# Final 1x1 convolution of the last four images rewritten as a seven-product Winograd–Strassen block multiply, with extra residual buffers

A Trainium2 kernel in Tile, reviewed for correctness before it was run.

## The reference

~~~python
import numpy as np
import jax
import jax.numpy as jnp
def _softmax(x, axis=-1):
    return jax.nn.softmax(x, axis=axis)
def _gelu(x):
    return jax.nn.gelu(x, approximate=True)
def _silu(x):
    return jax.nn.silu(x)
def _sigmoid(x):
    return jax.nn.sigmoid(x)
def _layernorm(x, axis=-1, eps=1e-5):
    m = jnp.mean(x, axis=axis, keepdims=True)
    v = jnp.var(x, axis=axis, keepdims=True)
    return (x - m) / jnp.sqrt(v + eps)
def _scatter_add(tgt, idx, src, axis=0):
    return tgt.at[idx].add(src)
def _segment_sum(src, seg, n):
    return jax.ops.segment_sum(src, seg, n)
kernel_name = 'mk_conv_seq_d2_conv_nchw1024_16bafa'
def setup_inputs(seed: int = 0):
    np.random.seed(seed)
    _w = jnp.asarray
    def _rec_inputs():
        import jax
        import jax.numpy as jnp
        _gk = jax.random.key(seed)
        x = -0.0003929 + 0.9999 * jax.random.normal(jax.random.fold_in(_gk, 1), (16, 1024, 32, 32), jnp.float32)
        return x
    x = _rec_inputs()
    def _L0_conv_setup():
        import jax, jax.numpy as jnp
        import numpy as np
        B, CIN, H, W = (16, 1024, 32, 32)
        WIDTH = 256
        OUT = 1024
        HEADS = WIDTH // 8
        KS = 3
        def unfold3x3(x):
            xp = jnp.pad(x, ((0, 0), (0, 0), (1, 1), (1, 1)))
            h, w = (x.shape[2], x.shape[3])
            patches = [xp[:, :, i:i + h, j:j + w] for i in range(KS) for j in range(KS)]
            return jnp.stack(patches, axis=2)
        def bn(x, s, b):
            return x * s[None, :, None, None] + b[None, :, None, None]
        def conv1x1(x, w):
            return jnp.einsum('bchw,oc->bohw', x, w)
        def self_att(x, wq, bnq_s, bnq_b, wk, bnk_s, bnk_b, wv, bnv_s, bnv_b, pos_h, pos_w, bnatt_s, bnatt_b):
            b, c, h, w = x.shape
            d = c // HEADS
            q = jax.nn.relu(bn(conv1x1(x, wq), bnq_s, bnq_b))
            k = jax.nn.relu(bn(conv1x1(x, wk), bnk_s, bnk_b))
            v = bn(conv1x1(x, wv), bnv_s, bnv_b)
            unfold_k = unfold3x3(k)
            pos = (pos_h + pos_w).reshape(1, c, KS * KS, 1, 1)
            kp = (unfold_k + pos).reshape(b, HEADS, d, KS * KS, h, w)
            qh = q.reshape(b, HEADS, d, h, w)
            attn = jnp.einsum('bgdhw,bgdkhw->bgkhw', qh, kp)
            attn = jax.nn.softmax(attn, axis=2)
            v_unf = unfold3x3(v).reshape(b, HEADS, d, KS * KS, h, w)
            out = jnp.einsum('bgdkhw,bgkhw->bgdhw', v_unf, attn).reshape(b, c, h, w)
            return jax.nn.relu(bn(out, bnatt_s, bnatt_b))
        key = jax.random.key(seed)
        ks = jax.random.split(key, 16)
        f = lambda k, shp, scale: jax.random.normal(k, shp, dtype=jnp.float32) * scale
        inp = {'x': f(ks[0], (B, CIN, H, W), 1.0), 'w_conv1': f(ks[1], (WIDTH, CIN), 1.0 / np.sqrt(CIN)), 'bn1_s': jnp.ones((WIDTH,), jnp.float32), 'bn1_b': jnp.zeros((WIDTH,), jnp.float32), 'wq': f(ks[2], (WIDTH, WIDTH), 1.0 / np.sqrt(WIDTH)), 'bnq_s': jnp.ones((WIDTH,), jnp.float32), 'bnq_b': jnp.zeros((WIDTH,), jnp.float32), 'wk': f(ks[3], (WIDTH, WIDTH), 1.0 / np.sqrt(WIDTH)), 'bnk_s': jnp.ones((WIDTH,), jnp.float32), 'bnk_b': jnp.zeros((WIDTH,), jnp.float32), 'wv': f(ks[4], (WIDTH, WIDTH), 1.0 / np.sqrt(WIDTH)), 'bnv_s': jnp.ones((WIDTH,), jnp.float32), 'bnv_b': jnp.zeros((WIDTH,), jnp.float32), 'pos_h': f(ks[5], (WIDTH, KS, 1), 1.0), 'pos_w': f(ks[6], (WIDTH, 1, KS), 1.0), 'bnatt_s': jnp.ones((WIDTH,), jnp.float32), 'bnatt_b': jnp.zeros((WIDTH,), jnp.float32), 'w_conv3': f(ks[7], (OUT, WIDTH), 1.0 / np.sqrt(WIDTH)), 'bn3_s': jnp.ones((OUT,), jnp.float32), 'bn3_b': jnp.zeros((OUT,), jnp.float32)}
        return inp
    _L0_conv_all = _L0_conv_setup()
    _L0_conv_in = {k: v for k, v in _L0_conv_all.items() if k in ('w_conv1', 'bn1_s', 'bn1_b', 'wq', 'bnq_s', 'bnq_b', 'wk', 'bnk_s', 'bnk_b', 'wv', 'bnv_s', 'bnv_b', 'pos_h', 'pos_w', 'bnatt_s', 'bnatt_b', 'w_conv3', 'bn3_s', 'bn3_b', )}
    del _L0_conv_all
    def _L1_conv_setup():
        import jax, jax.numpy as jnp
        import numpy as np
        EPS = 1e-05
        def _conv(x, w, stride=1, padding=0):
            return jax.lax.conv_general_dilated(x, w, window_strides=(stride, stride), padding=((padding, padding), (padding, padding)), dimension_numbers=('NCHW', 'OIHW', 'NCHW'))
        def _bn(x, gamma, beta, mean, var):
            inv = gamma / jnp.sqrt(var + EPS)
            return x * inv[None, :, None, None] + (beta - mean * inv)[None, :, None, None]
        key = jax.random.key(seed)
        ks = jax.random.split(key, 16)
        B, Cin, H, W = (64, 1024, 28, 28)
        width, Cout = (256, 1024)
        d = {}
        d['x'] = jax.random.normal(ks[0], (B, Cin, H, W), jnp.float32)
        d['w1'] = jax.random.normal(ks[1], (width, Cin, 1, 1), jnp.float32) * 0.03
        d['w2'] = jax.random.normal(ks[2], (width, width, 3, 3), jnp.float32) * 0.02
        d['w3'] = jax.random.normal(ks[3], (Cout, width, 1, 1), jnp.float32) * 0.03
        for i, c in [(1, width), (2, width), (3, Cout)]:
            d[f'g{i}'] = jnp.ones((c,), jnp.float32)
            d[f'b{i}'] = jnp.zeros((c,), jnp.float32)
            d[f'm{i}'] = jax.random.normal(ks[4 + i], (c,), jnp.float32) * 0.1
            d[f'v{i}'] = jax.random.uniform(ks[8 + i], (c,), jnp.float32, 0.5, 1.5)
        return d
    _L1_conv_all = _L1_conv_setup()
    _L1_conv_in = {k: v for k, v in _L1_conv_all.items() if k in ('w1', 'w2', 'w3', 'g1', 'b1', 'm1', 'v1', 'g2', 'b2', 'm2', 'v2', 'g3', 'b3', 'm3', 'v3', )}
    del _L1_conv_all
    return {
        "x": x,
        "L0_conv_w_conv1": _L0_conv_in["w_conv1"],
        "L0_conv_bn1_s": _L0_conv_in["bn1_s"],
        "L0_conv_bn1_b": _L0_conv_in["bn1_b"],
        "L0_conv_wq": _L0_conv_in["wq"],
        "L0_conv_bnq_s": _L0_conv_in["bnq_s"],
        "L0_conv_bnq_b": _L0_conv_in["bnq_b"],
        "L0_conv_wk": _L0_conv_in["wk"],
        "L0_conv_bnk_s": _L0_conv_in["bnk_s"],
        "L0_conv_bnk_b": _L0_conv_in["bnk_b"],
        "L0_conv_wv": _L0_conv_in["wv"],
        "L0_conv_bnv_s": _L0_conv_in["bnv_s"],
        "L0_conv_bnv_b": _L0_conv_in["bnv_b"],
        "L0_conv_pos_h": _L0_conv_in["pos_h"],
        "L0_conv_pos_w": _L0_conv_in["pos_w"],
        "L0_conv_bnatt_s": _L0_conv_in["bnatt_s"],
        "L0_conv_bnatt_b": _L0_conv_in["bnatt_b"],
        "L0_conv_w_conv3": _L0_conv_in["w_conv3"],
        "L0_conv_bn3_s": _L0_conv_in["bn3_s"],
        "L0_conv_bn3_b": _L0_conv_in["bn3_b"],
        "L1_conv_w1": _L1_conv_in["w1"],
        "L1_conv_w2": _L1_conv_in["w2"],
        "L1_conv_w3": _L1_conv_in["w3"],
        "L1_conv_g1": _L1_conv_in["g1"],
        "L1_conv_b1": _L1_conv_in["b1"],
        "L1_conv_m1": _L1_conv_in["m1"],
        "L1_conv_v1": _L1_conv_in["v1"],
        "L1_conv_g2": _L1_conv_in["g2"],
        "L1_conv_b2": _L1_conv_in["b2"],
        "L1_conv_m2": _L1_conv_in["m2"],
        "L1_conv_v2": _L1_conv_in["v2"],
        "L1_conv_g3": _L1_conv_in["g3"],
        "L1_conv_b3": _L1_conv_in["b3"],
        "L1_conv_m3": _L1_conv_in["m3"],
        "L1_conv_v3": _L1_conv_in["v3"],
    }
def reference(x, L0_conv_w_conv1, L0_conv_bn1_s, L0_conv_bn1_b, L0_conv_wq, L0_conv_bnq_s, L0_conv_bnq_b, L0_conv_wk, L0_conv_bnk_s, L0_conv_bnk_b, L0_conv_wv, L0_conv_bnv_s, L0_conv_bnv_b, L0_conv_pos_h, L0_conv_pos_w, L0_conv_bnatt_s, L0_conv_bnatt_b, L0_conv_w_conv3, L0_conv_bn3_s, L0_conv_bn3_b, L1_conv_w1, L1_conv_w2, L1_conv_w3, L1_conv_g1, L1_conv_b1, L1_conv_m1, L1_conv_v1, L1_conv_g2, L1_conv_b2, L1_conv_m2, L1_conv_v2, L1_conv_g3, L1_conv_b3, L1_conv_m3, L1_conv_v3):
    import jax
    import jax.numpy as jnp
    def _L0_conv_ref(x, w_conv1, bn1_s, bn1_b, wq, bnq_s, bnq_b, wk, bnk_s, bnk_b, wv, bnv_s, bnv_b, pos_h, pos_w, bnatt_s, bnatt_b, w_conv3, bn3_s, bn3_b):
        import jax, jax.numpy as jnp
        import numpy as np
        B, CIN, H, W = (16, 1024, 32, 32)
        WIDTH = 256
        OUT = 1024
        HEADS = WIDTH // 8
        KS = 3
        def unfold3x3(x):
            xp = jnp.pad(x, ((0, 0), (0, 0), (1, 1), (1, 1)))
            h, w = (x.shape[2], x.shape[3])
            patches = [xp[:, :, i:i + h, j:j + w] for i in range(KS) for j in range(KS)]
            return jnp.stack(patches, axis=2)
        def bn(x, s, b):
            return x * s[None, :, None, None] + b[None, :, None, None]
        def conv1x1(x, w):
            return jnp.einsum('bchw,oc->bohw', x, w)
        def self_att(x, wq, bnq_s, bnq_b, wk, bnk_s, bnk_b, wv, bnv_s, bnv_b, pos_h, pos_w, bnatt_s, bnatt_b):
            b, c, h, w = x.shape
            d = c // HEADS
            q = jax.nn.relu(bn(conv1x1(x, wq), bnq_s, bnq_b))
            k = jax.nn.relu(bn(conv1x1(x, wk), bnk_s, bnk_b))
            v = bn(conv1x1(x, wv), bnv_s, bnv_b)
            unfold_k = unfold3x3(k)
            pos = (pos_h + pos_w).reshape(1, c, KS * KS, 1, 1)
            kp = (unfold_k + pos).reshape(b, HEADS, d, KS * KS, h, w)
            qh = q.reshape(b, HEADS, d, h, w)
            attn = jnp.einsum('bgdhw,bgdkhw->bgkhw', qh, kp)
            attn = jax.nn.softmax(attn, axis=2)
            v_unf = unfold3x3(v).reshape(b, HEADS, d, KS * KS, h, w)
            out = jnp.einsum('bgdkhw,bgkhw->bgdhw', v_unf, attn).reshape(b, c, h, w)
            return jax.nn.relu(bn(out, bnatt_s, bnatt_b))
        residual = x
        h = jax.nn.relu(bn(conv1x1(x, w_conv1), bn1_s, bn1_b))
        h = self_att(h, wq, bnq_s, bnq_b, wk, bnk_s, bnk_b, wv, bnv_s, bnv_b, pos_h, pos_w, bnatt_s, bnatt_b)
        h = bn(conv1x1(h, w_conv3), bn3_s, bn3_b)
        return jax.nn.relu(h + residual)
    def _L1_conv_ref(x, w1, w2, w3, g1, b1, m1, v1, g2, b2, m2, v2, g3, b3, m3, v3):
        import jax, jax.numpy as jnp
        import numpy as np
        EPS = 1e-05
        def _conv(x, w, stride=1, padding=0):
            return jax.lax.conv_general_dilated(x, w, window_strides=(stride, stride), padding=((padding, padding), (padding, padding)), dimension_numbers=('NCHW', 'OIHW', 'NCHW'))
        def _bn(x, gamma, beta, mean, var):
            inv = gamma / jnp.sqrt(var + EPS)
            return x * inv[None, :, None, None] + (beta - mean * inv)[None, :, None, None]
        out = jax.nn.relu(_bn(_conv(x, w1), g1, b1, m1, v1))
        out = jax.nn.relu(_bn(_conv(out, w2, stride=1, padding=1), g2, b2, m2, v2))
        out = _bn(_conv(out, w3), g3, b3, m3, v3)
        return jax.nn.relu(out + x)
    def _gn(v, G=32, eps=1e-5):
        B_, C_, H_, W_ = v.shape
        g = v.reshape(B_, G, C_ // G, H_, W_)
        m = jnp.mean(g, axis=(2, 3, 4), keepdims=True)
        s = jnp.var(g, axis=(2, 3, 4), keepdims=True)
        return ((g - m) / jnp.sqrt(s + eps)).reshape(v.shape)
    def _ln_c(v, eps=1e-6):
        m = jnp.mean(v, axis=1, keepdims=True)
        s = jnp.var(v, axis=1, keepdims=True)
        return (v - m) / jnp.sqrt(s + eps)
    def _ln_t(v, eps=1e-5):
        m = jnp.mean(v, axis=-1, keepdims=True)
        s = jnp.var(v, axis=-1, keepdims=True)
        return (v - m) / jnp.sqrt(s + eps)
    def _to_tokens(v):
        B_, C_, H_, W_ = v.shape
        return v.reshape(B_, C_, H_ * W_).transpose(0, 2, 1)
    def _from_tokens(t, like):
        B_, C_, H_, W_ = like.shape
        return t.transpose(0, 2, 1).reshape(B_, C_, H_, W_)
    x = _L0_conv_ref(x, L0_conv_w_conv1, L0_conv_bn1_s, L0_conv_bn1_b, L0_conv_wq, L0_conv_bnq_s, L0_conv_bnq_b, L0_conv_wk, L0_conv_bnk_s, L0_conv_bnk_b, L0_conv_wv, L0_conv_bnv_s, L0_conv_bnv_b, L0_conv_pos_h, L0_conv_pos_w, L0_conv_bnatt_s, L0_conv_bnatt_b, L0_conv_w_conv3, L0_conv_bn3_s, L0_conv_bn3_b)
    x = _L1_conv_ref(x, L1_conv_w1, L1_conv_w2, L1_conv_w3, L1_conv_g1, L1_conv_b1, L1_conv_m1, L1_conv_v1, L1_conv_g2, L1_conv_b2, L1_conv_m2, L1_conv_v2, L1_conv_g3, L1_conv_b3, L1_conv_m3, L1_conv_v3)
    return x
~~~

## The kernel before

This version passed the check below.

Parts that the change does not touch are left out, as marked.

~~~python
from contextlib import ExitStack
import concourse.bass as bass
import concourse.tile as tile
from concourse import mybir
from concourse._compat import with_exitstack
from concourse.ap import AP
F32 = mybir.dt.float32
AF = mybir.ActivationFunctionType
ALU = mybir.AluOpType
AX = mybir.AxisListType
P = 128
B, C, H, W = 16, 1024, 32, 32
HW = H * W
WID = 256
NC = C // P
NW = WID // P
HALF = HW // 2
HROWS = H // 2
KK = 9
HEAD_DIM = 8
EPS = 1e-5
RELU = AF.Relu
CHUNKS, RESULTS = 5, 4
NJ = 4
JROWS = H // NJ
JPIX = JROWS * W
PW = W + 2
HALO = (JROWS + 2) * PW
NPOS = 4
FIRST = 4
G = P // HEAD_DIM
NH = NW * G
NI = 6
NK = 4
TR = H // 4
TILES = TR * TR
VROWS = H + 4
VW = 36
PLACES = (26, 0, 9, 18, 27, 1)
LINES = 2 * (TR + 1) - 1
PART = LINES * TR
_PARAMS = [
# ... lines 43 to 54 left out
_COL = {}
_NPAR = 0
# ... lines 57 to 59 left out
_NBN = NW + NW + NC
@with_exitstack
def sa_bottleneck_kernel(ctx: ExitStack, tc: tile.TileContext, x, w1t, wqkvt, w3t, u1t, u2t, u3t, params, out):
    nc = tc.nc
    ctx.enter_context(tc.manual_schedule())
    const = ctx.enter_context(tc.tile_pool(name="const", bufs=1))
    wpool = ctx.enter_context(tc.tile_pool(name="wpool", bufs=5))
    xpool = ctx.enter_context(tc.tile_pool(name="xpool", bufs=CHUNKS))
    rpool = ctx.enter_context(tc.tile_pool(name="rpool", bufs=RESULTS))
    hpool = ctx.enter_context(tc.tile_pool(name="hpool", bufs=5))
    apool = ctx.enter_context(tc.tile_pool(name="apool", bufs=1))
    ppool = ctx.enter_context(tc.tile_pool(name="ppool", bufs=2))
    zpool = ctx.enter_context(tc.tile_pool(name="zpool", bufs=3))
    psum = ctx.enter_context(tc.tile_pool(name="psum", bufs=4, space=bass.MemoryType.PSUM))
    dram = ctx.enter_context(tc.tile_pool(name="dram", bufs=1, space=bass.MemoryType.DRAM))
    par = const.tile([P, _NPAR], F32, tag="par", name="par")
    nc.scalar.dma_start(par, params)
    uw = dram.tile([NI, 3, P, NW, 2, WID], F32, tag="uw", name="uw")
    ws = dram.tile([2, 2, P, NW, C // 2], F32, tag="ws", name="ws")
    COLUMNS = (1, 3, 2, 4, 0, 5)
    ROWS = ((1, 2), (3, 4), (0, 5))
# ... lines 81 to 91 left out
    def more_weights():
        if not queue:
            return
        key = name, of, half = queue.pop(0)
        t = wpool.tile([P, HW], F32, tag="w", name=f"{name}{half}_{of[0]}")
        src = source(name, half)
        n, k = src.shape[-1], 1
        for d in src.shape[1:-1]:
            k *= d
        view = t[:, : k * n].rearrange("p (c n) -> p c n", n=n)
        if len(src.shape) == 4:
            view = t.rearrange("p (m j o) -> p m j o", m=NW, j=2)
        if of[1] == 0 and name == "w1":
            for part in (slice(0, 1), slice(1, k)) if half == 0 else (slice(0, k),):
                nc.sync.dma_start(view[:, part], src[:, part])
        else:
            nc.sync.dma_start(view, src)
        pieces[key] = view
    def done_with(key):
        if last_use[key] == now[0]:
            more_weights()
    now = [0]
# ... lines 114 to 117 left out
    bn_inv = const.tile([P, _NBN], F32, tag="bn_inv", name="bn_inv")
    bn_sh = const.tile([P, _NBN], F32, tag="bn_sh", name="bn_sh")
    bn_a = const.tile([P, _NBN], F32, tag="bn_a", name="bn_a")
    bn_r = const.tile([P, _NBN], F32, tag="bn_r", name="bn_r")
    bn_t = const.tile([P, _NBN], F32, tag="bn_t", name="bn_t")
    def norms():
        nc.vector.tensor_scalar(bn_a, bn_block("L1_conv_v1"), EPS, None, ALU.add)
        nc.scalar.activation(bn_r, bn_a, AF.Sqrt)
        nc.vector.reciprocal(bn_t, bn_r)
        nc.vector.tensor_mul(bn_t, bn_t, bn_a)
        nc.vector.tensor_add(bn_t, bn_t, bn_r)
        nc.vector.tensor_scalar(bn_t, bn_t, 0.5, None, ALU.mult)
        nc.vector.reciprocal(bn_r, bn_t)
        nc.vector.tensor_mul(bn_inv, bn_r, bn_block("L1_conv_g1"))
        nc.vector.tensor_mul(bn_t, bn_inv, bn_block("L1_conv_m1"))
        nc.vector.tensor_sub(bn_sh, bn_block("L1_conv_b1"), bn_t)
    members = const.tile([P, G], F32, tag="members", name="members")
    nc.gpsimd.memset(members, 1.0)
    for base, sign in ((0, 1), (HEAD_DIM - 1, -1)):
        nc.gpsimd.affine_select(
            out=members,
            in_=members,
            compare_op=ALU.is_ge,
            fill=0.0,
            base=base,
            pattern=[[-sign * HEAD_DIM, G]],
            channel_multiplier=sign,
        )
    offsets = const.tile([P, NW, NPOS], F32, tag="offsets", name="offsets")
    pos = const.tile([P, NW, G, NPOS], F32, tag="pos", name="pos")
    def position_table():
        for n in range(NW):
            for half, name in enumerate(("L0_conv_pos_h", "L0_conv_pos_w")):
                nc.vector.tensor_tensor(
                    offsets[:, n, 2 * half : 2 * half + 2],
                    col(name, 3 * n, 2),
                    col(name, 3 * n + 2).to_broadcast([P, 2]),
                    ALU.subtract,
                )
            nc.vector.tensor_tensor(
                pos[:, n],
                members.unsqueeze(2).to_broadcast([P, G, NPOS]),
                offsets[:, n].unsqueeze(1).to_broadcast([P, G, NPOS]),
                ALU.mult,
            )
    kp = const.tile([P, NW, H + 2, PW], F32, tag="kp", name="kp")
    nc.gpsimd.memset(kp, 0.0)
    vh = const.tile([P, NW * VROWS, VW], F32, tag="vh", name="vh")
    scaled, scales = {}, []
    def load_scaled():
        rooms = vh.rearrange("p r w -> p (r w)"), hpool.tile([P, 2 * HW], F32, tag="h", name="scaled")
        for which, src in enumerate((w3t, u3t)):
            for half in range(2):
                at = rooms[which][:, half * HW :][:, :HW].rearrange("p (n o) -> p n o", n=NW)
                nc.gpsimd.dma_start(at, src.rearrange("(n p) o -> p n o", p=P)[:, :, halves(half)])
                scaled[which, half] = at
    def clear_hidden():
        nc.gpsimd.memset(vh, 0.0)
    def scale_rows():
        for which, scale in enumerate((col("L0_conv_bn3_s", 0, NC), bn_inv[:, 2 * NW : 2 * NW + NC])):
            row = dram.tile([P, NC], F32, tag=f"row{which}", name="row")
            nc.gpsimd.dma_start(row, scale)
            t = zpool.tile([P, HW], F32, tag="z", name="scales")
            nc.gpsimd.dma_start(t, AP(row.tensor, row.offset, [[0, P], [1, C]]))
            scales.append(t)
    def scale_weights():
        for which in range(2):
            scale = scales[which].rearrange("p (m o) -> p o m", o=NC)
            shape = [P, NW, NC // 2, P]
            for half in range(2):
                t = scaled[which, half].rearrange("p n (o m) -> p n o m", m=P)
                nc.vector.tensor_tensor(
                    t, t, scale[:, half * NC // 2 :][:, : NC // 2].unsqueeze(1).to_broadcast(shape), ALU.mult
                )
                nc.sync.dma_start(ws[which, half], scaled[which, half])
                yield 1.3
    taps = []
    def load_taps(m):
        n = 3 * WID
        tag, shape = (("e", [P, KK, JPIX]), ("bnv", [P, HEAD_DIM, HALO]))[m]
        t = apool.tile(shape, F32, tag=tag, name="g").rearrange("p a b -> p (a b)")
        g = [t[:, i * n : (i + 1) * n] for i in range(3)]
        for i in range(3):
            nc.gpsimd.dma_start(g[i], u2t[m * P : (m + 1) * P, i * n : (i + 1) * n])
        taps.append(g)
    def winograd_weights():
        n = 3 * WID
        first, second = (ppool.tile([P, 4 * HW], F32, tag="t", name="g") for _ in range(2))
        one, two, three = first[:, : 2 * HW], first[:, 2 * HW :], second[:, : 2 * HW]
        def sums(dst, a, s, t0, t1):
            nc.scalar.activation(t0, a[1], AF.Identity, scale=-1 / 6)
            nc.scalar.activation(t1, a[1], AF.Identity, scale=1 / 12)
            nc.vector.tensor_add(s, a[0], a[2])
            for to, op in zip(dst[1:3], (ALU.add, ALU.subtract)):
                nc.vector.scalar_tensor_tensor(to, s, -1 / 6, t0, ALU.mult, op)
            nc.vector.scalar_tensor_tensor(s, a[0], 0.25, a[2], ALU.mult, ALU.add)
            for to, op in zip(dst[3:5], (ALU.add, ALU.subtract)):
                nc.vector.scalar_tensor_tensor(to, s, 1 / 6, t1, ALU.mult, op)
            nc.scalar.activation(dst[0], a[0], AF.Identity, scale=0.25)
            if dst[5] is not None:
                nc.scalar.activation(dst[5], a[2], AF.Identity)
        def along(m, i, row):
            t = hpool.tile([P, 2 * HW], F32, tag="h", name="u")[:, : NI * WID]
            u = t.rearrange("p (j o) -> p j o", j=NI)
            small = three[:, 2 * n :].rearrange("p (j o) -> p j o", o=WID)
            sums(
                [u[:, COLUMNS.index(j)] for j in range(NI)],
                [row[:, j * WID : (j + 1) * WID] for j in range(3)],
                small[:, 0], small[:, 1], one[:, 2 * n : 2 * n + WID],
            )
            nc.sync.dma_start(uw[i, :, :, m].rearrange("k p j o -> p k (j o)"), t.rearrange("p (k n) -> p k n", k=3))
        for m, g in enumerate(taps):
            rows_ = [one[:, :n], one[:, n : 2 * n], two[:, :n], two[:, n : 2 * n], three[:, :n]]
            s, t = three[:, n : 2 * n], second[:, 2 * HW :]
            sums(rows_ + [None], g, s, t[:, :n], t[:, n : 2 * n])
            yield 6.0
            for i, row in enumerate(rows_ + [g[2]]):
                along(m, i, row)
                yield 3.0
    def inside(t, n):
        return t[:, n, 1 : 1 + H, 1 : 1 + W]
    def rows(ap):
        return ap.rearrange("p (r w) -> p r w", w=W)
    def halves(half):
        return slice(half * HALF, (half + 1) * HALF)
    loads, loaded, stored, live = [], {}, {}, [0]
    def more_loads():
        while loads and live[0] < CHUNKS + RESULTS - 1:
            kind, b, c = loads[0]
            spare = kind == "x" and b < 2 and c >= CHUNKS
            if live[0] >= CHUNKS and not (kind == "x" and b < 2):
                return
            if kind == "V":
                if forms.get((b, c[1] == 2), 0) < NK:
                    return
                src = form_room(b)[c[0], c[1]].rearrange("p k j e -> p (k j e)")
            elif kind == "r":
                if (b, c) not in stored:
                    return
                src = stored[b, c]
            else:
                src = x[b, c * P : (c + 1) * P, :]
            name = f"{kind}_{b}_{c}".translate(str.maketrans(" ,", "__", "()"))
            if spare:
                t = rpool.tile([P, HW], F32, tag="r", name=name)
            else:
                t = xpool.tile([P, NK * 2 * PART], F32, tag="x", name=name)
                t = t if kind == "V" else t[:, :HW]
            (nc.scalar if kind == "x" and b == 0 else nc.gpsimd).dma_start(t, src)
            loaded[loads.pop(0)] = t
            live[0] += 1
    def free():
        live[0] -= 1
        more_loads()
    def piece(name, half):
        return name, owner[now[0], name, half], half
    def reduce_part(c, ps, src, name, first=0, last=NC - 1):
        key = piece(name, c * 2 // NC)
        wt = pieces[key]
        for n in range(NW):
            for half in range(2):
                nc.tensor.matmul(
                    ps[n][:, halves(half)],
                    wt[:, c % (NC // 2), n * P : (n + 1) * P],
                    src[:, halves(half)],
                    start=(c == first),
                    stop=(c == last),
                )
        if c % (NC // 2) == NC // 2 - 1:
            done_with(key)
    def two_sums():
        return [psum.tile([P, HW], F32, tag="ps", name="ps") for _ in range(NW)]
    class Expand:
        def __init__(self, name, b, kind, shift):
            self.name, self.b, self.kind, self.shift = name, b, kind, shift
            self.ahead = {}
        def seed(self, o):
            ps = psum.tile([P, HW], F32, tag="ps", name="ps")
            nc.scalar.activation(ps, loaded.pop((self.kind, self.b, o)), AF.Identity)
            self.ahead[o] = ps
            live[0] -= 1
            more_loads()
        def products(self, o):
            key = piece(self.name, o * 2 // NC)
            for n in range(NW):
                for half in range(2):
                    nc.tensor.matmul(
                        self.ahead[o][:, halves(half)],
                        pieces[key][:, n, o % (NC // 2) * P :][:, :P],
                        self.src[:, n, halves(half)],
                        start=False,
                        stop=(n == NW - 1),
                        skip_group_check=True,
                    )
            if o % (NC // 2) == NC // 2 - 1:
                done_with(key)
        def result(self, o, to):
            t = rpool.tile([P, HW], F32, tag="r", name="result")
            ps, to_ = self.ahead.pop(o), t
            if self.kind == "s":
                ps, to_ = ps.rearrange("p (n j) -> p j n", j=4), t.rearrange("p (j n) -> p j n", j=4)
            else:
                ps, to_ = ps.rearrange("p (j n) -> p n j", j=4), t.rearrange("p (n j) -> p n j", j=4)
            if (self.kind, self.b, o) == ("r", B - 1, NC - 1):
                one, two = slice(0, JPIX // 2), slice(JPIX // 2, JPIX)
                nc.scalar.activation(to_[:, one], ps[:, one], RELU, bias=self.shift(o), scale=1.0)
                nc.vector.tensor_scalar(to_[:, two], ps[:, two], self.shift(o), 0.0, ALU.add, ALU.max)
                nc.scalar.dma_start(to[:, :HALF], t[:, :HALF])
                nc.sync.dma_start(to[:, HALF:], t[:, HALF:])
                return t
            nc.scalar.activation(to_, ps, RELU, bias=self.shift(o), scale=1.0)
            nc.gpsimd.dma_start(to, t)
            return t
    sums = {}
    def expand(name, b):
        if (name, b) not in sums:
            sums[name, b] = (
                Expand(name, b, "s", lambda o: col("L0_conv_bn3_b", o))
                if name == "w3"
                else Expand(name, b, "r", lambda o: bn_sh[:, 2 * NW + o : 2 * NW + o + 1])
            )
        return sums[name, b]
    hidden, projected, attended = {}, {}, {}
    GAP = 5.0
    CHUNK, RELAY, EXP, LATE = 3.43, 13.0, 2.0, 30.0
    def by_quarter(name, b, width, per):
        t = dram.tile([NJ, NW, P * per // HEAD_DIM, width], F32, tag=f"{name}{b}", name=name)
        return t.rearrange("j n c w -> n c j w"), t.rearrange("j n (g d) w -> (j n g) (d w)", d=per)
    def project(b):
        h = hidden.pop(b)
        def conv(which, n):
            ps = psum.tile([P, HW], F32, tag="ps", name="ps")
            name, at = ("wqk", which * WID) if which < 2 else ("wv", 0)
            key, at = piece(name, 0), at + n * P
            for m in range(NW):
                for half in range(2):
                    nc.tensor.matmul(
                        ps[:, halves(half)],
                        pieces[key][:, m, at : at + P],
                        h[:, m, halves(half)],
                        start=(m == 0),
                        stop=(m == NW - 1),
                    )
            if n == NW - 1 and which:
                done_with(key)
            return ps
        def norm(dst, src, name, n, func):
            nc.scalar.activation(
                dst, src, func,
                bias=col(f"L0_conv_{name}_b", n), scale=col(f"L0_conv_{name}_s", n),
            )
        def halo(name, which, func):
            room, backs[name] = by_quarter(name, b, HALO, HEAD_DIM)
            for n in range(NW):
                norm(inside(kp, n), rows(conv(which, n)), name, n, func)
                block = kp[:, n]
                nc.sync.dma_start(
                    room[n], AP(block.tensor, block.offset, [block.ap[0], [JROWS * PW, NJ], [1, HALO]])
                )
                yield CHUNK
        backs = relaid[b] = {}
        q = hpool.tile([P, NW, HW], F32, tag="h", name=f"q_{b}")
        room, backs["q"] = by_quarter("q", b, JPIX, HEAD_DIM)
        def positions():
            ps = psum.tile([P, HW], F32, tag="ps", name="ps")
            for half in range(2):
                for n in range(NW):
                    nc.tensor.matmul(
                        ps[n * G * NPOS : (n + 1) * G * NPOS, halves(half)],
                        pos[:, n].rearrange("p g t -> p (g t)"),
                        q[:, n, halves(half)],
                        start=True,
                        stop=True,
                    )
            by_offset = zpool.tile([P, HW], F32, tag="z", name="by_offset")
            nc.scalar.activation(by_offset, ps, AF.Identity)
            room, backs["pos"] = by_quarter("pos", b, JPIX, NPOS)
            by_offset = by_offset.rearrange("p (j w) -> p j w", j=NJ)
            for n in range(NW):
                nc.gpsimd.dma_start(room[n], by_offset[n * G * NPOS : (n + 1) * G * NPOS])
        k = halo("bnk", 1, RELU)
        yield next(k)
        for n in range(NW):
            norm(q[:, n, :], conv(0, n), "bnq", n, RELU)
            nc.gpsimd.dma_start(room[n], q[:, n, :].rearrange("p (j w) -> p j w", j=NJ))
            yield CHUNK
        yield next(k)
        positions()
        side.add(b)
        written.add(("qk", b))
        relay("qk", b)
        yield 2.5
        for n, cost in enumerate(halo("bnv", 2, AF.Identity)):
            if n:
                written.add(("v", b))
                relay("v", b)
            yield cost
    moves = []
    def more_moves(now):
        while moves and moves[0][0] <= now:
            moves.pop(0)[1]()
    relaid, written, room_for, come = {}, set(), {("qk", 0), ("v", 0)}, {}
    def relay(what, b):
        if not ((what, b) in written and (what, b) in room_for):
            return
        moved, backs = projected.setdefault(b, {}), relaid[b]
# ... lines 424 to 427 left out
        def move(name, tag, shape):
            t = apool.tile([P] + shape, F32, tag=tag, name=f"{tag}_{b}")
# ... lines 430 to 443 left out
    def logits(b):
        qc, kc = (projected[b][name] for name in ("q", "bnk"))
        e = apool.tile([P, KK, JPIX], F32, tag="e", name=f"e_{b}")
        t = ppool.tile([P, 2, HEAD_DIM, JPIX], F32, tag="t", name="prod")
# ... lines 448 to 469 left out
        def tree(op, to):
            t = zpool.tile([P, 4, JPIX], F32, tag="z", name="tree")
# ... lines 472 to 475 left out
        mx = apool.tile([P, JPIX], F32, tag="mx", name="mx")
# ... lines 477 to 491 left out
    def weighted(b):
        e, tree = weights_of.pop(b)
        vc = projected.pop(b)["bnv"]
        both = ppool.tile([P, 2, HEAD_DIM, JPIX], F32, tag="t", name="acc")
# ... lines 496 to 508 left out
        for k in range(1, KK):
            if k == FIRST:
                se = apool.tile([P, JPIX], F32, tag="mx", name="se")
# ... lines 512 to 525 left out
    def fetch_attended():
        b = next_fused[0]
        if b in summed and b not in attended and b not in relu_done:
            a = attended[b] = hpool.tile([P, NW, HW], F32, tag="h", name=f"a_{b}")
# ... lines 530 to 547 left out
    def form_room(b):
        b -= b % NK
        if b not in form_rooms:
            form_rooms[b] = dram.tile([NI, 3, P, NK, 2, PART], F32, tag=f"v{b}", name="v")
        return form_rooms[b]
    def transform(b, src):
        def scaled_sum(to, a, by, b):
            nc.vector.scalar_tensor_tensor(to, a, by, b, ALU.mult, ALU.add)
        def first_two(to, d):
# ... lines 557 to 570 left out
        t = ppool.tile([P, 4 * HW], F32, tag="t", name="form")[:, : NI * LINES * VW]
# ... lines 572 to 578 left out
        for make, two in pairs:
            v = [zpool.tile([P, HW], F32, tag="z", name="v")[:, : NI * PART] for _ in two]
# ... lines 581 to 592 left out
    def winograd_conv(b):
        ys = [hpool.tile([P, NW, HW], F32, tag="h", name=f"y_{b + k}") for k in range(NK)]
# ... lines 595 to 601 left out
        room = ppool.tile([P, 4 * HW], F32, tag="t", name="z")
        def products(i, two):
            if i not in acc:
                acc[i] = psum.tile([P, 2, NK, NW, TILES], F32, tag="ps", name="ps")
# ... lines 606 to 621 left out
        def pair(t):
            return t.rearrange("p (a n t) -> p a n t", a=2, t=TILES)
        def bank(i, at):
            return acc[i][:, at].rearrange("p k n t -> p (k n) t")
        def by_place(t):
            return t.rearrange("p (n j t) -> p j n t", j=4, t=TILES)
        def copied(i, of, by):
            t = of[i] = zpool.tile([P, HW], F32, tag="z", name="z")
            nc.scalar.activation(t, acc[i].rearrange("p a k n t -> p (a k n t)"), AF.Identity, scale=by)
        def scaled_sum(to, a, by, b):
            nc.vector.scalar_tensor_tensor(to, a, by, b, ALU.mult, ALU.add)
        def along(i):
# ... lines 634 to 682 left out
    hidden_one = {}
    def finish_winograd(b):
        y = hidden_one[b]
        for n in range(NW):
# ... lines 687 to 690 left out
    class Side:
        def __init__(self):
            self.tensor = self.vector = 8.0
            self.jobs, self.firsts, self.exp, self.ready = [], [], None, {}
            self.held = False
        def add(self, b):
            self.jobs.append({"b": b, "parts": attend(b), "needs": "qk", "at": 0.0})
        def first(self, parts, at, late):
            self.firsts.append({"parts": parts, "at": at, "late": late})
        def begins(self):
# ... lines 701 to 743 left out
        def run(self):
            while True:
                if self.exp and not self.held and self.exp[0] < self.tensor + 4.0:
                    self.fire()
                if self.begins()[1] >= self.tensor + 4.0:
                    return
                self.step()
        def passes(self, us, leave=True):
            self.tensor += us
            more_moves(self.tensor)
            if leave:
                self.run()
        def other(self, us):
            self.vector = max(self.vector, self.tensor) + us
        def finish(self, b):
            more_moves(1e6)
            while any(job["b"] == b for job in self.jobs):
                if self.exp and not self.firsts:
                    self.tensor = max(self.tensor, self.exp[0])
                    self.fire()
                self.step()
# ... lines 765 to 767 left out
        def until(self, us):
            self.tensor = max(self.tensor, us)
            self.run()
    side = Side()
    stages = []
    for text in (
        "P0 P1 P2 P3 F0 P4 F1 P5 P6 F2 P7 F3 C8 Q8 W0 V8 C9 U0 Q9 V9 U1 U2 U3",
# ... lines 775 to 777 left out
    ):
        for word in text.split():
            b, _, of = word[1:].partition(":")
            for letter in "CQV" if word[0] == "P" else word[0]:
                kind = {"C": "conv1", "Q": "qk", "V": "v", "F": "fused", "W": "wino", "U": "u3"}[letter]
                order = [int(o) for o in of] or list(range(NC))
                if kind == "fused" and stages and stages[-1][0] == "fused" and stages[-1][2][0] == 0:
                    order = order[NC // 2 :] + order[: NC // 2]
                stages.append((kind, int(b), order))
    def weights_of_stage(kind, b, of):
        if kind == "conv1":
            return [("w1", half) for half in range(2)]
        if kind == "qk":
            return [("wqk", 0)]
        if kind == "v":
            return [("wv", 0)]
        if kind == "fused":
            return [(name, half) for half in (of[0] * 2 // NC, of[-1] * 2 // NC) for name in ("w3", "u1")]
        if kind == "wino":
            return [(f"U{i}", part) for two in ROWS for part in range(3) for i in two]
        if kind == "u3":
            return [("u3", half) for half in sorted({o * 2 // NC for o in of})]
        return []
    owner, near = {}, {}
    for at, (kind, b, of) in enumerate(stages):
        for name, half in weights_of_stage(kind, b, of):
            before, whose = near.get((name, half), (-9, b))
            if at - before > (3 if name[1:] != "3" and name != "u1" or name == "u3" else 1):
                whose = (b, at)
                queue.append((name, whose, half))
            owner[at, name, half] = whose
            near[name, half] = at, whose
            last_use[name, whose, half] = at
        if kind == "wino":
            loads += [("V", b, (i, part)) for two in ROWS for part in range(3) for i in two]
        else:
            loads += [
                (what, b, c)
                for c in of
                for what in {"conv1": ["x"], "fused": ["s"], "u3": ["r"]}.get(kind, [])
            ]
    projections = {}
    def first_conv(b):
        ps = two_sums()
        for c in range(NC):
            reduce_part(c, ps, loaded.pop(("x", b, c)), "w1")
            free()
            if c == NC - 1:
                h = hidden[b] = hpool.tile([P, NW, HW], F32, tag="h", name=f"h_{b}")
                for n in range(NW):
                    nc.scalar.activation(
                        h[:, n, :], ps[n], RELU, bias=col("L0_conv_bn1_b", n), scale=col("L0_conv_bn1_s", n)
                    )
                if b == 2:
                    side.release()
            yield CHUNK
    def hidden_rows(n):
        return AP(vh.tensor, vh.offset + (n * VROWS + 1) * VW, [vh.ap[0], [9, 4], [VW, H], [1, TR]])
    DEFERRED = (13,)
    kept = {}
    sources = {}
    def fetch_hidden(b):
        src = ppool.tile([P, 4 * HW], F32, tag="t", name="hidden")[:, : NW * VROWS * VW]
        nc.sync.dma_start(src, kept[b])
        sources[b] = src.rearrange("p (r w) -> p r w", w=VW)
    def fetched(b):
# ... lines 844 to 846 left out
    def fused(b, of, then):
        side.finish(b)
        if b == B - 1:
            for c in DEFERRED:
                side.first(transform(c, sources[c]) if c in sources else fetched(c), 0.0, 0.0)
        fetch_attended()
        side.until(side.ready[b])
        finish_attended(b)
        conv3 = expand("w3", b)
        conv3.src = attended.pop(b)
        following = [(conv3, o) for o in of[2:]] + then
        done, ps = {}, None
        for at in range(NC + 1):
            if at < NC:
                o = of[at]
                conv3.products(o)
                room = stored[b, o] = dram.tile([P, HW], F32, tag=f"r{b}_{o}", name="r")
                done[o] = conv3.result(o, room)
                if at < len(following):
                    into, which = following[at]
                    into.seed(which)
                yield CHUNK
            if at:
                ps = ps or two_sums()
                reduce_part(of[at - 1], ps, done.pop(of[at - 1]), "u1", of[0], of[-1])
                if at == NC:
                    side.finish_firsts()
                    for n in range(NW):
                        nc.scalar.activation(
                            hidden_rows(n), ps[n].rearrange("p (j r c) -> p j r c", j=4, c=TR), RELU,
                            bias=bn_sh[:, n : n + 1], scale=bn_inv[:, n : n + 1],
                        )
                    if b in DEFERRED:
                        kept[b] = dram.tile([P, NW * VROWS * VW], F32, tag=f"h{b}", name="kept")
                        nc.sync.dma_start(kept[b], vh.rearrange("p r w -> p (r w)"))
                    else:
                        late = 0.0 if b % NK == NK - 1 else LATE
                        side.first(transform(b, vh), side.tensor + CHUNK + 6.0, side.tensor + late)
                yield CHUNK
    def last_sum(b, of, then):
        last = expand("u3", b)
        last.src = hidden_one[b]
        following = [(last, o) for o in of[2:]] + then
        for at, o in enumerate(of):
            last.products(o)
            if at < len(following):
                into, which = following[at]
                into.seed(which)
            last.result(o, out[b, o * P : (o + 1) * P, :])
            yield CHUNK
    def seeds(at):
        if at < len(stages):
            kind, b, of = stages[at]
            if kind in ("fused", "u3"):
                return [(expand("w3" if kind == "fused" else "u3", b), o) for o in of[:2]]
        return []
    hooks = {}
    def run(at):
        now[0] = at
        kind, b, of = stages[at]
        then = seeds(at + 1)
        for after in stages[at : at + 3]:
            if after[0] == "fused":
                next_fused[0] = after[1]
                break
        fetch_attended()
        if kind == "fused":
            parts, count = fused(b, of, then), 2 * NC
        elif kind == "u3":
            parts, count = last_sum(b, of, then), len(of)
        elif kind == "conv1":
            parts, count = first_conv(b), NC
        elif kind == "qk":
            parts, count = projections.setdefault(b, project(b)), 5
        elif kind == "v":
            parts, count = projections[b], 2
        else:
            side.finish_firsts()
            parts, count = winograd_conv(b), 18
        alone = kind not in ("fused", "u3")
        for part in range(count):
            if alone and then and part >= count - 2 and kind != "wino":
                into, which = then[part - count + 2]
                if which not in into.ahead:
                    into.seed(which)
            if made and (kind, part) in (("conv1", 4), ("u3", count - 2)):
                finish_winograd(made.pop(0))
            cost = next(parts)
            if part == 0 and kind == "fused" and stages[at + 1][0] == "fused":
                next_fused[0] = stages[at + 1][1]
            fetch_attended()
            side.passes(cost, leave=kind != "wino" or part < 10)
            if kind != "wino":
                for c in list(attended):
                    if side.ready[c] + 8 < side.tensor:
                        finish_attended(c)
            if (kind, b, part) in hooks:
                hooks[kind, b, part]()
        if kind == "wino":
            made.extend(range(b, b + NK))
            for into, which in then:
                into.seed(which)
    made = []
    def at_first():
        more_weights()
        more_loads()
        norms()
        for m in range(NW):
            load_taps(m)
        load_scaled()
        scale_rows()
        for _ in range(3):
            more_weights()
        position_table()
        side.first(winograd_weights(), 24.0, 0.0)
        side.first(scale_weights(), 24.0, 0.0)
        hooks["conv1", 2, 0] = clear_hidden
    at_first()
    for at in range(len(stages)):
        run(at)
def kernel(**inputs):
    import numpy as _np
    import concourse.bacc as _bacc
    import concourse.tile as _tile
    from concourse import mybir as _mybir
    from concourse.bass_utils import run_bass_kernel_spmd as _run
    a = {name: _np.asarray(v) for name, v in inputs.items()}
    def columns(v):
        v = v.reshape(-1, P, v.size // v.shape[0])
        return v.transpose(1, 0, 2).reshape(P, -1)
    layout = {
        "x": a["x"].reshape(B, C, HW),
# ... lines 979 to 981 left out
        "u1t": a["L1_conv_w1"].reshape(WID, C).T,
        "u2t": a["L1_conv_w2"].transpose(1, 2, 3, 0).reshape(WID, KK * WID),
        "u3t": a["L1_conv_w3"].reshape(C, WID).T,
        "params": _np.concatenate([columns(a[name]) for name, _ in _PARAMS], axis=1),
# ... lines 986 to 988 left out
    for name, v in layout.items():
        v = _np.ascontiguousarray(v)
        arrays[f"in_{name}_dram"] = v
        args.append(
            nc.dram_tensor(f"in_{name}_dram", v.shape, _mybir.dt.from_np(v.dtype), kind="ExternalInput").ap()
        )
    args.append(nc.dram_tensor("out_0_dram", (B, C, HW), _mybir.dt.float32, kind="ExternalOutput").ap())
# ... lines 996 to 1000 left out
~~~

## The change

For the last four images the closing 256-to-1024 convolution is done with seven half-size products per pair of output blocks instead of eight. The weight sums are formed once in the idle attention buffers, and each image's activation differences are formed while the previous image is multiplied. Partial products are shared in PSUM and added by VectorE onto the prefetched residual, which ScalarE then shifts, rectifies and reorders. Attention buffers that are no longer needed also serve as extra prefetch rooms, so the shorter tensor work is not held up by loads.

~~~diff
--- before.py
+++ after.py
@@ -243,10 +243,11 @@
     loads, loaded, stored, live = [], {}, {}, [0]
     def more_loads():
         while loads and live[0] < CHUNKS + RESULTS - 1:
             kind, b, c = loads[0]
+            late = kind == "r" and b >= B - NK
             spare = kind == "x" and b < 2 and c >= CHUNKS
-            if live[0] >= CHUNKS and not (kind == "x" and b < 2):
+            if live[0] >= CHUNKS and not (kind == "x" and b < 2) and not (late and late_rooms):
                 return
             if kind == "V":
                 if forms.get((b, c[1] == 2), 0) < NK:
                     return
@@ -257,16 +258,26 @@
                 src = stored[b, c]
             else:
                 src = x[b, c * P : (c + 1) * P, :]
             name = f"{kind}_{b}_{c}".translate(str.maketrans(" ,", "__", "()"))
-            if spare:
+            if late and live[0] >= CHUNKS:
+                t = late_of[loads[0]] = late_rooms.pop(0)
+                live[0] -= 1
+            elif spare:
                 t = rpool.tile([P, HW], F32, tag="r", name=name)
             else:
                 t = xpool.tile([P, NK * 2 * PART], F32, tag="x", name=name)
                 t = t if kind == "V" else t[:, :HW]
             (nc.scalar if kind == "x" and b == 0 else nc.gpsimd).dma_start(t, src)
             loaded[loads.pop(0)] = t
             live[0] += 1
+    late_rooms, late_of = [], {}
+    def free_late(key):
+        if key in late_of:
+            late_rooms.append(late_of.pop(key))
+        else:
+            live[0] -= 1
+        more_loads()
     def free():
         live[0] -= 1
         more_loads()
     def piece(name, half):
@@ -896,11 +907,128 @@
             yield CHUNK
     def seeds(at):
         if at < len(stages):
             kind, b, of = stages[at]
-            if kind in ("fused", "u3"):
+            if kind == "fused" or (kind == "u3" and b < B - NK):
                 return [(expand("w3" if kind == "fused" else "u3", b), o) for o in of[:2]]
         return []
+    blocks, changes = {}, {}
+    def late_weights():
+        s = apool.tile([P, KK, JPIX], F32, tag="e", name="s").rearrange("p a b -> p (a b)")[:, : 4 * HALF]
+        s = s.rearrange("p (s q o) -> p s q o", s=4, o=P)
+        at = [(kind, b) for kind, b, of in stages].index(("u3", B - NK))
+        for half in range(2):
+            a = pieces["u3", owner[at, "u3", half], half].rearrange("p n (q m o) -> p n m q o", m=2, o=P)
+            s1, s2, s3, s4 = (s[:, i, 2 * half : 2 * half + 2] for i in range(4))
+            a11, a12, a21, a22 = a[:, 0, 0], a[:, 1, 0], a[:, 0, 1], a[:, 1, 1]
+            nc.vector.tensor_tensor(s1, a21, a22, ALU.add)
+            nc.vector.tensor_tensor(s2, s1, a11, ALU.subtract)
+            nc.vector.tensor_tensor(s3, a11, a21, ALU.subtract)
+            nc.vector.tensor_tensor(s4, a12, s2, ALU.subtract)
+        blocks["s"] = s
+        rooms = [
+            apool.tile([P] + shape, F32, tag=tag, name=tag).rearrange("p d w -> p (d w)")
+            for tag, shape in (("bnv", [HEAD_DIM, HALO]), ("bnk", [HEAD_DIM, HALO]), ("qc", [HEAD_DIM, JPIX]),
+                               ("pc", [NPOS, JPIX]))
+        ]
+        rooms.append(kp.rearrange("p n r w -> p (n r w)"))
+        hidden_ = vh.rearrange("p r w -> p (r w)")
+        for k, t in enumerate(rooms[:3] + rooms[4:]):
+            changes[B - NK + k] = t[:, : 3 * HALF].rearrange("p (t w) -> p t w", t=3)
+        late_rooms.extend([rooms[0][:, 3 * HALF :][:, :HW], rooms[1][:, 3 * HALF :][:, :HW], rooms[3]])
+        late_rooms.extend([hidden_[:, :HW], hidden_[:, HW : 2 * HW]])
+    def change(b):
+        y, t = hidden_one[b], changes[b]
+        b11, b12, b21, b22 = (y[:, n, halves(half)] for n in range(2) for half in range(2))
+        t1, t2, t3 = (t[:, i] for i in range(3))
+        t4 = b12
+        nc.vector.tensor_tensor(t3, b22, b12, ALU.subtract)
+        yield
+        nc.vector.tensor_tensor(t1, b12, b11, ALU.subtract)
+        yield
+        nc.vector.tensor_tensor(t2, b22, t1, ALU.subtract)
+        yield
+        nc.vector.tensor_tensor(t4, b21, t2, ALU.subtract)
+        blocks[b] = {1: b11, 2: b21, 3: b22, 4: t4, 5: t1, 6: t2, 7: t3}
+        yield
+    class Pair:
+        def __init__(self, b, q):
+            self.b, self.q = b, q
+            self.first, self.second = (psum.tile([P, HW], F32, tag="ps", name="ps") for _ in range(2))
+            self.r = [loaded.pop(("r", b, 2 * q + m)) for m in range(2)]
+            nc.scalar.activation(self.second[:, HALF:], self.r[0][:, HALF:], AF.Identity)
+        def add(self, m, half, ps):
+            to = self.r[m][:, halves(half)]
+            nc.vector.tensor_tensor(to, ps, to, ALU.add)
+        def product(self, i):
+            bank = {1: (0, 0), 6: (0, 0), 5: (0, 0), 7: (0, 1), 4: (0, 1), 2: (1, 0), 3: (1, 1)}[i]
+            ps = (self.first, self.second)[bank[0]][:, halves(bank[1])]
+            a = pieces[piece("u3", self.q // 2)]
+            o = self.q % 2 * 2 * P
+            if i in (1, 2, 4):
+                w = {1: a[:, 0, o : o + P], 2: a[:, 1, o : o + P], 4: a[:, 1, o + P : o + 2 * P]}[i]
+            else:
+                w = blocks["s"][:, {5: 0, 6: 1, 7: 2, 3: 3}[i], self.q]
+            by = blocks[self.b][i] if i > 3 else hidden_one[self.b][:, i > 1, halves(i == 3)]
+            nc.tensor.matmul(ps, w, by, start=i in (1, 2, 7), stop=True, skip_group_check=True)
+            if i in (1, 2):
+                self.add(0, 0, ps)
+            elif i == 6:
+                self.add(1, 0, ps)
+            elif i == 5:
+                self.add(1, 1, ps)
+                self.add(0, 1, ps)
+            elif i == 7:
+                self.add(1, 1, ps)
+            elif i == 4:
+                self.add(1, 0, ps)
+            else:
+                nc.scalar.activation(self.r[0][:, HALF:], ps, AF.Identity)
+        def result(self, m):
+            o = 2 * self.q + m
+            t = rpool.tile([P, HW], F32, tag="r", name="result")
+            to = out[self.b, o * P : (o + 1) * P, :]
+            r_, t_ = self.r[m].rearrange("p (j n) -> p j n", j=4), t.rearrange("p (n j) -> p j n", j=4)
+            shift = bn_sh[:, 2 * NW + o : 2 * NW + o + 1]
+            if (self.b, o) == (B - 1, NC - 2):
+                one, two = slice(0, JPIX // 2), slice(JPIX // 2, JPIX)
+                nc.scalar.activation(t_[:, :, one], r_[:, :, one], RELU, bias=shift, scale=1.0)
+                nc.vector.tensor_scalar(t_[:, :, two], r_[:, :, two], shift, 0.0, ALU.add, ALU.max)
+                nc.scalar.dma_start(to[:, :HALF], t[:, :HALF])
+                nc.sync.dma_start(to[:, HALF:], t[:, HALF:])
+            else:
+                nc.scalar.activation(t_, r_, RELU, bias=shift, scale=1.0)
+                nc.gpsimd.dma_start(to, t)
+            free_late(("r", self.b, o))
+    def late_sums():
+        last_one, next_one = None, Pair(B - NK, 0)
+        next_one.product(1)
+        for b in range(B - NK, B):
+            steps = iter(())
+            for q in range(NC // 2):
+                this = next_one
+                if q == 0 and b < B - 1:
+                    finish_winograd(b + 1)
+                    steps = change(b + 1)
+                if last_one:
+                    last_one.product(5)
+                    for m in range(2):
+                        last_one.result(m)
+                end = (b, q) == (B - 1, NC // 2 - 1)
+                for i in (7, 6, 3, 5, 4) if end else (7, 2, 6, 3, 4) if last_one else (2, 3, 7, 6, 4):
+                    this.product(i)
+                if end:
+                    this.result(1)
+                    this.product(2)
+                    this.result(0)
+                else:
+                    for _ in range((0, 1, 2, 1)[q]):
+                        next(steps, None)
+                    next_one = Pair(*((b, q + 1) if q + 1 < NC // 2 else (b + 1, 0)))
+                    next_one.product(1)
+                last_one = this
+                yield 6.0
+    late = late_sums()
     hooks = {}
     def run(at):
         now[0] = at
         kind, b, of = stages[at]
@@ -911,8 +1039,10 @@
                 break
         fetch_attended()
         if kind == "fused":
             parts, count = fused(b, of, then), 2 * NC
+        elif kind == "u3" and b >= B - NK:
+            parts, count = late, NC // 2
         elif kind == "u3":
             parts, count = last_sum(b, of, then), len(of)
         elif kind == "conv1":
             parts, count = first_conv(b), NC
@@ -921,17 +1051,23 @@
         elif kind == "v":
             parts, count = projections[b], 2
         else:
             side.finish_firsts()
+            if b == B - NK:
+                late_weights()
             parts, count = winograd_conv(b), 18
         alone = kind not in ("fused", "u3")
         for part in range(count):
             if alone and then and part >= count - 2 and kind != "wino":
                 into, which = then[part - count + 2]
                 if which not in into.ahead:
                     into.seed(which)
-            if made and (kind, part) in (("conv1", 4), ("u3", count - 2)):
-                finish_winograd(made.pop(0))
+            if made and (kind, part) in (("conv1", 4), ("u3", count - 2)) and b < B - NK:
+                one = made.pop(0)
+                finish_winograd(one)
+                if one == B - NK:
+                    for _ in change(one):
+                        pass
             cost = next(parts)
             if part == 0 and kind == "fused" and stages[at + 1][0] == "fused":
                 next_fused[0] = stages[at + 1][1]
             fetch_attended()
~~~

## The check

The check is the build for the chip, then a run in the instruction-level simulator with its race detector on. The run must end, and the outputs must be finite and agree with the reference within bounds. The ways it can end:

A. it passes
B. a data race: two accesses to the same memory (SBUF, PSUM or DRAM) that nothing orders, a PSUM bank conflict among them
C. a semaphore race: a wait that different increments can meet, or an increment or clear that is not ordered with a wait and can change what the wait sees
D. deadlock or hang: instructions wait on each other for ever, whether the build finds the cycle, the simulator stops, or the run times out
E. NaN or inf turns up in an output or on the way
F. wrong values: finite, but they differ from the reference by more than the check allows
G. a read of memory that was never written or still holds another tile's data, or an access out of bounds
H. the build refuses the kernel: no space, an operand or instruction that the hardware rules do not allow, or a check of the builder such as low-precision accumulation
I. the chip stops the program with an error

## The review, before the run

**Algebra.** `a` is indexed [input half, output block], so `a12 = a[:, 1, 0]` and `a21 = a[:, 0, 1]` are right. S1 to S4 and T1 to T3 are the Winograd forms, and T4 has its sign turned (`b21 - t2`).
- C11 = P1+P2.
- C12 = P1+P6+P5+P3. Expanded, this gives A11·B12+A12·B22.
- C21 = P1+P6+P7+P4, which gives A21·B11+A22·B21.
- C22 = P1+P6+P5+P7.

The `add` calls produce exactly these sums. T4 overwrites `b12` after its last read, and no product uses B12 itself.

**PSUM.** The first tile's low bank takes P1 (start), then P6, then P5. Its high bank takes P7 (start), then P4. The second tile's low bank takes P2, and its high bank takes a ScalarE seed followed by P3 with `start=False`. The Trainium skill's PSUM page says a seeded accumulation works only where the written bits are set. Every matmul of `Pair` covers a full 128×512 bank, and `Expand` already relies on the same state. All three orders keep P1 before P6 before P5, P7 before P4, and P3's copy-back before P5's `add(0, 1)`.

**PSUM slots.** There are four two-bank tiles. A new `Pair` is built after `last_one` has finished P5 and its results, so only `this` and `next_one` hold tiles, four in all. Each VectorE add reads one PSUM operand.

**Step counts.** `change` yields four times and `(0, 1, 2, 1)` sums to four, so `blocks[b + 1]` exists before image b+1 needs products 4 to 7. `late_sums` yields 16 times, matching four stages of `NC // 2`. In the final pair, `result(1)` follows 6, 7, 5 and 4, and `result(0)` follows 2.

**Rooms.** `changes` needs 1536 floats: bnv and bnk hold 2720, qc 2048, kp 2312. The late rooms end at 2560 of 2720 in bnv and bnk. The pc room is exactly 1024, and vh gives 2048 of 2592. Image 15's attention and the transforms are issued before `late_weights()`, through `side.finish` and `side.finish_firsts()`. Tile orders the remaining accesses.

**Load accounting.** A late room leaves `live` unchanged. Otherwise a late load takes an xpool tile only while `live` is below 5. `free_late` undoes the matching case after the ScalarE read. In the last four `u3` stages the xpool tiles are freed in allocation order while loads remain.

**Layout.** `r` is stored as (j n). `result` writes r[j·256+n] to t[4n+j], the same mapping as before. The split tail covers n<128, which is the first 512 outputs.

**Places that rest on left-out lines.**
- `late_weights` needs the u3 pieces resident when the last `wino` stage begins. That holds only if an earlier u3 stage is within the retention gap.
- The tags `bnk`, `qc` and `pc` must already exist, because SBUF is nearly full.
- `hidden_one[...][:, i > 1, ...]` indexes with a bool, which acts as an integer.

**Least trusted.** `finish_winograd` is now guarded by `and b < B - NK` for both kinds of stage. The aim is to stop late u3 stages popping `made`, but the guard also skips `("conv1", 4)` for images 12 to 15. If image 4 or image 8 was finished during such a conv1 stage, its u3 stage would read y without its norm and relu. The pops would then shift by one. Image 12 might not be the one popped before its own stage, leaving `blocks[12]` missing. Two popping stages between the last wino and U12 would instead finish image 13 twice. hpool's five slots allow only one older image there beside four ys, which makes that unlikely. The stage list that decides the conv1 case is not visible. A shifted chain would most likely surface as a missing key during tracing, and the finely chosen product orders suggest the schedule was traced.

Chances: A 66, B 2, C 1, D 3, E 1, F 14, G 3, H 9, I 1.

Forecast: A

## The result

The version gave wrong values.

~~~text
output 0 (16, 1024, 32, 32): relative error 1.129e-01 (under 2e-2 is asked for); farthest at (4, 217, 18, 13): 1.0705469846725464 for 0.02077328786253929
~~~

## The repair

A later version passed the same check. Against the failing version:

~~~diff
--- before.py
+++ after.py
@@ -1055,19 +1055,19 @@
             if b == B - NK:
                 late_weights()
             parts, count = winograd_conv(b), 18
         alone = kind not in ("fused", "u3")
         for part in range(count):
             if alone and then and part >= count - 2 and kind != "wino":
                 into, which = then[part - count + 2]
                 if which not in into.ahead:
                     into.seed(which)
-            if made and (kind, part) in (("conv1", 4), ("u3", count - 2)) and b < B - NK:
+            if made and (kind, part) in (("conv1", 4), ("u3", count - 2)) and parts is not late:
                 one = made.pop(0)
                 finish_winograd(one)
                 if one == B - NK:
                     for _ in change(one):
                         pass
             cost = next(parts)
             if part == 0 and kind == "fused" and stages[at + 1][0] == "fused":
                 next_fused[0] = stages[at + 1][1]
             fetch_attended()
~~~

## Why

**The fault.** The failing version put `and b < B - NK` on the line that finishes Winograd images: `if made and (kind, part) in (("conv1", 4), ("u3", count - 2)) and b < B - NK:`. The aim is to stop the last four `u3` stages from popping `made`, because `late_sums` now calls `finish_winograd(b + 1)` itself. But `b` is the image of the running stage, and the line serves `conv1` stages too. In a `conv1` stage `b` is the image being convolved, which runs far ahead of the image being finished. With `B - NK` equal to 12, every `conv1` stage of images 12 to 15 lost its chance to pop.

**How `made` drains.** The printed schedule line ends `W0 V8 C9 U0 Q9 V9 U1 U2 U3`.
- `W0` ends with `made` holding 0 to 3.
- Part 4 of `C9` pops image 0, before `U0` reads it.
- Part 6 of `U0` pops 1, part 6 of `U1` pops 2, and part 6 of `U2` pops 3.
- `U3` finds the list empty.

So the `conv1` pop is what gets this group's first image ready, and the convolution is nine images ahead of it. The schedule lines after this one are left out. With about the same offset, image 4's pop belongs to a `conv1` stage of images 12 to 15, which the new guard skips.

**The wrong values.** If the later lines repeat this pattern and `U4` has eight parts, as `U0` has, it then starts on a `y` that `finish_winograd` has not touched. The first pop comes at part 6, ahead of that part's `next(parts)`. By then `last.products(o)` has run for six output blocks with the unfinished `y`. That pop takes image 4, so images 5, 6 and 7 slip in the same way, each finished at part 6 of its own stage. `U7` takes the pop for which `U3` had no use, so the list drains and nothing fails at build.

The body of `finish_winograd` is left out. In the reference, what stands between the 3x3 convolution and the last 1x1 one is the second norm and relu.

The message fits. The farthest point is `(4, 217, 18, 13)`, in image 4, and channel 217 lies in output block 1, one of the first six. The error is finite because `y` had been written, only not finished. No race is reported because the late finish stands after those reads in the code, and Tile keeps that order.

**The repair.** Its one changed condition replaces `b < B - NK` with `parts is not late`. `parts` is `late` only in the `u3` stages of images 12 to 15, so those still do not pop, while every `conv1` stage can pop again. Image 4 is finished before its sum. This cures the cause. The seven-product algebra, the PSUM seeding, the late rooms and the load counting were not changed and pass with it.

**Not settled.** Which `conv1` stage should have finished image 4, and whether images 5 to 11 were also wrong, is not shown: the message names one point and one total, and the later schedule lines are left out. The build did end, so `change` had run for image 12 before `late_sums` used its blocks.

## On a chip

Most likely yes: the chip would read the same unfinished `y` and give wrong outputs, and nothing in the code would make it raise an error, because the order of finishing and reading `y` is fixed when the Python code emits the instructions. This rests on the code; no chip run is shown.

## The review in hindsight

The review named the cause and still chose A. It wrote that the guard "also skips `("conv1", 4)` for images 12 to 15" and that image 4's "u3 stage would read y without its norm and relu", which is what the result bears out.

The step that went wrong is: "A shifted chain would most likely surface as a missing key during tracing, and the finely chosen product orders suggest the schedule was traced." It assumed, without counting, that one lost pop carries on to image 12. The printed line `W0 V8 C9 U0 Q9 V9 U1 U2 U3` gives five chances to pop for four images: `C9`, `U0`, `U1`, `U2`, `U3`. The fifth is spare, so in a group laid out like this one a lost `conv1` pop is absorbed inside the group and nothing need be missing later.

The same line shows that `C9` finishes image 0. About nine images ahead of image 4 is inside the guarded range. That pointed to F for images 4 to 7 even with the later lines left out, and care over product orders says nothing about this guard. The algebra, PSUM and room checks agree with the passing repair.

## What to carry to other kernels

When a condition on a loop index is added to a line that several kinds of stage share, work out what the index means in each kind: in a software pipeline the front stage's image can be many ahead of the one being finished. Count the chances to pop a queue against its entries, group by group. A spare chance can absorb a lost one, so the queue still drains and the build succeeds while each item is processed too late. Under Tile, a finishing step emitted after its reader is ordered after it and raises no race; here it was the comparison with the reference that showed it.
